# A change to a kernel

A Trainium2 kernel in raw Bass. Each change is traced through the code before it is run; then its result is given, and at the end why.

## The inputs

From the reference program:

~~~python
kernel_name = 'mk_cond_resid_d4_seqx_r4_03d825'
~~~

The reference program's inputs, by name, type and shape:

~~~text
x: float32 [64, 64, 512]
itok_B_1_198: int32 [64]
itok_B_0_7: int32 [64]
itok_B_0_6: int32 [64]
itok_B_0_3: int32 [64]
L0_cond_weights: float32 [200, 64, 64]
L1_cond_weights: float32 [8, 64, 64]
L2_cond_W: float32 [512, 512]
L2_cond_A: float32 [8, 16, 512]
L2_cond_Bm: float32 [8, 512, 16]
L2_cond_scalings: float32 [8]
L3_cond_W_base: float32 [512, 512]
L3_cond_Wt: float32 [512, 512]
L3_cond_A: float32 [4, 16, 512]
L3_cond_B_w: float32 [4, 512, 16]
L3_cond_Wp: float32 [512, 512]
L3_cond_scaling: float32 [4]
~~~

## The kernel

This version passes the check below. Parts that the changes do not touch are left out, as marked.

~~~python
from contextlib import ExitStack
import concourse.bass as bass
from concourse import mybir
F32 = mybir.dt.float32
F32R = mybir.dt.float32r
I32 = mybir.dt.int32
ALU = mybir.AluOpType
ACT = mybir.ActivationFunctionType
ET = mybir.EngineType
NP = 32
KC = 4
NX = 4
NS = 4
# ... lines 14 to 20 stand in the diff
A3T, A2T, B2T, B3T, A2N = 0, 256, 768, 1280, 1536
WA_COLS = 2048
ID, MB, AM, SC2, SC3 = 0, 128, 130, 138, 139
CC_COLS = 140
def build(nc, xT, wa, cc, w2, wbt, wt, wpt, w0t, w1, ivec, ireg, icon, out):
    vd = nc.dram_tensor("v_table", (384, 512), F32).ap()
    with ExitStack() as ctx:
        def sb(name, shape, dt=F32):
            return ctx.enter_context(nc.sbuf_tensor(name, shape, dt))
        X = sb("X", [128, NX, 2, KC, 128])
        XS = sb("XS", [128, NS, KC, 256], F32R)
        FH = sb("FH", [128, KC, 512], F32R)
        FL = sb("FL", [128, KC, 512], F32R)
        TA2 = sb("TA2", [128, 8, 8, 16], F32R)
# ... lines 35 to 47 stand in the diff
        US = sb("US", [128, NU, 2, 128], F32R)
        WA = sb("WA", [128, WA_COLS])
        CC = sb("CC", [128, CC_COLS])
# ... lines 51 to 57 stand in the diff
        AMS = sb("AMS", [128, 8])
        BDM = sb("BDM", [128, 8, 64])
        T3 = sb("T3", [128, 2, 512])
        V2S = sb("V2S", [128, 2, 512], F32R)
        V3S = sb("V3S", [64, 2, 512], F32R)
        IV = sb("IV", [128, 64], I32)
        IC = sb("IC", [128, 2], I32)
        IX = sb("IX", [128, 64], I32)
# ... lines 66 to 81 stand in the diff
        s_g = [sem(f"s_g{i}") for i in range(2)]
        s_vt = sem("s_vt")
        def step(e, name, fn):
            steps[e].append(fn)
            place[e][name] = len(steps[e])
        def after(eng, e, *name):
            eng.wait_ge(done[e], place[e][name])
        def prod(eng, o, pairs):
            for n, (l, r) in enumerate(pairs):
                last = eng.matmul(o, l, r, start=(n == 0), stop=(n == len(pairs) - 1))
            return last
        def twice(ap, n=64):
# ... lines 94 to 101 stand in the diff
                            [(WT[:, k, 128 * c:128 * c + 128], twice(wa_k(A3T, 64, k))) for k in range(KC)])
            return last
        def pe_v3(eng):
            eng.wait_ge(s_in["wpt"], 16)
            return prod(eng, V3B[0:64, :], [(wa_k(B3T, 64, k), WPT[:, k, :]) for k in range(KC)])
        def pe_bp(eng):
# ... lines 108 to 146 stand in the diff
                return eng.matmul(bank[f"M{i % 2}"][:, 0:128], BD0[:, s, :], BD1[:, s, :], start=True, stop=True)
            return f
        def pe_lr1(i):
# ... lines 150 to 157 stand in the diff
                            [(TAP[:, i % NTA, 2 * k:2 * k + 2, :].rearrange("p h n -> p (h n)"),
                              XS[:, i % NS, k, :]) for k in range(KC)])
# ... lines 160 to 167 stand in the diff
                o, s = bank[f"Y{i % 2}"][:, :], i % NS
                for k in range(KC):
# ... lines 170 to 176 stand in the diff
                return eng.matmul(o, US[:, i % NU, 1, :], VP[:, i % NV, :], start=False, stop=True)
            return f
        def pe_left(i):
# ... lines 180 to 185 stand in the diff
                return prod(eng, bank[f"Z{i % 2}"][:, :],
                            [(m[:, 0, :], y[:, 0, :]), (m[:, 0, :], y[:, 1, :]), (m[:, 1, :], y[:, 0, :])])
            return f
        def act_copy(out_, in_, *waits):
            def f(eng):
                for w in waits:
                    w(eng)
                return eng.activation(out_, in_, ACT.Copy)
            return f
        def w_step(e, *name):
            return lambda eng: after(eng, e, *name)
        def w_sem(s, v):
            return lambda eng: eng.wait_ge(s, v)
        def act_vh(dst, src, scale, *waits):
            def f(eng):
                for w in waits:
                    w(eng)
                return eng.activation(dst, src, ACT.Copy, scale=scale)
            return f
        def act_xh(i):
            def f(eng):
                g = i // 2
# ... lines 208 to 213 stand in the diff
            def f(eng):
                after(eng, "pe", "lr1", i)
                if i >= NU:
                    after(eng, "dve", "du", i - NU)
                u = bank[f"U{i % 2}"]
                eng.activation(CU[0:64, i % NU, :], u[64:128, 0:256], ACT.Copy)
                return eng.activation(CU[64:128, i % NU, :], u[0:64, 0:256], ACT.Copy)
            return f
        def act_uh(i):
# ... lines 223 to 229 stand in the diff
                                          scale=CC[:, MB + b:MB + b + 1])
                return last
            return f
        def act_mh(i):
            def f(eng):
                after(eng, "pe", "m", i)
                if i >= NM:
                    after(eng, "pe", "left", i - NM)
                return eng.activation(MS[:, i % NM, 0, :], bank[f"M{i % 2}"][:, 0:128], ACT.Copy)
# ... lines 239 to 245 stand in the diff
            return f
        def act_out(i):
            def f(eng):
                g = i // 2
                after(eng, "pe", "left", i)
                if g >= NO:
                    eng.wait_ge(s_o[g % NO], 16 * (g // NO))
                return eng.activation(OUT[:, g % NO, i % 2, :], bank[f"Z{i % 2}"][:, :], ACT.Copy)
            return f
        def f32(ap):
            return ap.bitcast(F32)
        def minus(dst, src, high, *waits):
            def f(eng):
                for w in waits:
# ... lines 260 to 273 stand in the diff
            eng.tensor_scalar(IX[:, 0:32], IV[:, 0:32], 64.0, None, ALU.mult)
            return eng.tensor_scalar(IX[:, 32:64], IV[:, 32:64], 16.0, None, ALU.mult)
        def dve_idx2(eng):
            after(eng, "dve", "idx")
            for j in range(2):
                t = IX[:, 32 * j:32 * j + 32]
                last = eng.tensor_tensor(t, t, IC[:, j:j + 1].broadcast_to([128, 32]), ALU.add)
            return last
        def dve_w1(eng):
            eng.wait_ge(s_in["w1"], 32)
            eng.wait_ge(s_in["cc"], 16)
            for h in range(2):
                p = slice(64 * h, 64 * h + 64)
                last = eng.tensor_tensor(W1I[p, :, :], W1R[p, :, :],
                                         CC[p, 64 * h:64 * h + 64].rearrange("p (o n) -> p o n", o=1)
                                         .broadcast_to([64, 8, 64]), ALU.add)
            return last
        def dve_ams(eng):
            eng.wait_ge(s_in["cc"], 16)
            return eng.tensor_scalar(AMS[:, :], CC[:, AM:AM + 8], CC[:, SC2:SC2 + 1], None, ALU.mult)
# ... lines 294 to 302 stand in the diff
            def f(eng):
                after(eng, "pe", "a3", k)
                after(eng, "act", "base")
                if k >= 2:
                    after(eng, "dve", "a3l", k - 2)
                    after(eng, "act", "a3h", k - 2)
                return eng.tensor_tensor(T3[:, k % 2, :].rearrange("p (a n) -> p a n", a=8),
                                         A3B[k][:, :].rearrange("p (a n) -> p a n", a=8),
                                         BASE[:, k:k + 1, :].broadcast_to([128, 8, 64]), ALU.add)
            return f
        def dve_vl(dst, src, scale, high, *waits):
            def f(eng):
                for w in waits:
                    w(eng)
                return eng.scalar_tensor_tensor(out=dst, in0=src, scalar=scale, in1=f32(high),
                                                op0=ALU.mult, op1=ALU.subtract)
            return f
        def dve_xl(i):
            def f(eng):
                after(eng, "act", "xh", i)
                return eng.tensor_tensor(XS[:, i % NS, :, 128:256], X[:, (i // 2) % NX, i % 2, :, :],
                                         f32(XS[:, i % NS, :, 0:128]), ALU.subtract)
            return f
        def dve_tap(i, sel):
            def f(eng):
                if i >= NTA:
                    after(eng, "pe", "lr1", i - NTA)
                if i == 0:
                    after(eng, "dve", "a3l", 3)
                    after(eng, "dve", "a2l")
                for b in range(2):
                    a, e = sel[2 * i + b]
                    c = 32 * b
                    eng.tensor_copy(TAP[:, i % NTA, :, c:c + 16],
                                    TA2[:, bass.DynSlice(a, 1), :, :].rearrange("p o k r -> p (o k) r"))
                    last = eng.tensor_copy(TAP[:, i % NTA, :, c + 16:c + 32],
                                           TA3[:, bass.DynSlice(a, 1), bass.DynSlice(e, 1), :, :]
                                           .rearrange("p o q k r -> p (o q k) r"))
                return last
            return f
        def dve_du(i):
            def f(eng):
                after(eng, "act", "cu", i)
                if i >= NU:
                    after(eng, "dve", "uu", i - NU)
                return eng.tensor_tensor(DU[:, i % NU, :], bank[f"U{i % 2}"][:, 0:256], CU[:, i % NU, :], ALU.add)
            return f
        def dve_uu(i):
            def f(eng):
                after(eng, "dve", "du", i)
                if i >= NU:
                    after(eng, "act", "uh", i - NU)
                    after(eng, "dve", "ul", i - NU)
                d = DU[:, i % NU, :]
                return eng.tensor_tensor(UU[:, i % NU, :], d[:, 0:128], d[:, 128:256], ALU.add)
            return f
        def dve_ul(i):
            def f(eng):
                after(eng, "act", "uh", i)
                for b in range(2):
                    c = slice(64 * b, 64 * b + 64)
                    last = eng.scalar_tensor_tensor(out=US[:, i % NU, 1, c], in0=UU[:, i % NU, c],
                                                    scalar=CC[:, MB + b:MB + b + 1],
                                                    in1=f32(US[:, i % NU, 0, c]), op0=ALU.mult, op1=ALU.subtract)
                return last
            return f
        def dve_ml(i):
            return minus(MS[:, i % NM, 1, :], bank[f"M{i % 2}"][:, 0:128], MS[:, i % NM, 0, :],
                         w_step("act", "mh", i))
        def dve_yl(i):
            return minus(YS[:, i % NY, 1, :], bank[f"Y{i % 2}"][:, :], YS[:, i % NY, 0, :],
                         w_step("act", "yh", i))
# ... lines 375 to 387 stand in the diff
                                           ).then_inc(s_g[q % 2], 16)
            return f
        def pool_v(i):
            def f(eng):
                after(eng, "pool", "bd", i // QB)
# ... lines 393 to 399 stand in the diff
            return f
        def pool_bd(q, sel):
            def f(eng):
                if q == 0:
                    after(eng, "pool", "zero")
                    after(eng, "dve", "w1i")
                    eng.wait_ge(s_in["cc"], 16)
                if q >= 2:
                    after(eng, "pe", "m", QB * (q - 1) - 1)
                for g in range(q, min(q + 2, NP // QB)):
                    eng.wait_ge(s_g[g % 2], 16 * QB * (g // 2 + 1))
                for i in range(max(QB * (q - 1), 0), QB * q):
                    eng.wait_ge(s_v[i % NV], 16 * (i // NV + 1))
                for j in range(QB):
                    i = QB * q + j
                    for b in range(2):
                        p, c = slice(64 * b, 64 * b + 64), slice(64 * b, 64 * b + 64)
                        eng.tensor_copy(BD1[p, i % (2 * QB), c],
                                        W1I[p, bass.DynSlice(sel[2 * i + b], 1), :].rearrange("p o n -> p (o n)"))
                r = slice(QB * (q % 2), QB * (q % 2) + QB)
                for b in range(2):
                    p, c = slice(64 * b, 64 * b + 64), slice(64 * b, 64 * b + 64)
                    last = eng.tensor_tensor(BD0[p, r, c], W0G[p, r, :],
                                             CC[p, 64 * b:64 * b + 64].rearrange("p (o n) -> p o n", o=1)
# ... lines 424 to 447 stand in the diff
        def act_a2h(eng):
            eng.wait_ge(s_in["wa"], 16)
            for k in range(KC):
                last = eng.activation(TA2[:, :, 2 * k, :], a2v[:, k, :, :], ACT.Copy)
            return last
        def dve_a2l(eng):
            after(eng, "act", "a2h")
            for k in range(KC):
# ... lines 456 to 480 stand in the diff
                step("act", ("yh", i - 1), act_yh(i - 1))
            if i + 1 < NP:
                step("act", ("uh", i + 1), act_uh(i + 1))
                step("act", ("mh", i + 1), act_mh(i + 1))
            if i >= 2:
# ... lines 486 to 506 stand in the diff
                step("dve", ("t3", k + 2), dve_t3(k + 2))
        selp, seld = {}, {}
        def loads(eng_t, off, count, most):
            return nc.values_load_multi_w_load_instructions(
                IR[0:1, off:off + count], engines=[eng_t], min_val=0, max_val=most,
                skip_runtime_bounds_check_because="rows of the adapter tables, by the reference")[1]
        def load_ae(g):
            def f(eng):
                a = loads(ET.DVE, 64 + 16 * g, 16, 7)
                e = loads(ET.DVE, 128 + 16 * g, 16, 3)
# ... lines 517 to 536 stand in the diff
            if 1 <= i <= NP:
                step("dve", ("yl", i - 1), dve_yl(i - 1))
            if i + 1 < NP:
                step("dve", ("ul", i + 1), dve_ul(i + 1))
                step("dve", ("ml", i + 1), dve_ml(i + 1))
            if i + 2 < NP:
                if (i + 2) % 8 == 0:
                    pre[("dve", ("tap", i + 2))] = load_ae((i + 2) // 8)
                step("dve", ("tap", i + 2), dve_tap(i + 2, seld))
            if i + 3 < NP:
                step("dve", ("xl", i + 3), dve_xl(i + 3))
        def load_w1(g):
            def f(eng):
# ... lines 550 to 556 stand in the diff
            if q + 2 < NQ:
                pool.append((None, pool_w0(q + 2)))
            if q + 1 < NQ:
                pool.append((("bd", q + 1), pool_bd(q + 1, selp)))
        n = 0
# ... lines 562 to 568 stand in the diff
                first = pre.get((e, names[n + 1]))
                if first:
                    first(eng)
                fn(eng).then_inc(done[e], 1)
# ... lines 573 to 589 stand in the diff
                eng.dma_start(X[:, g % NX, :, :, :], xT[g]).then_inc(s_x[g % NX], 16)
            def store(g):
                after(eng, "act", "out", 2 * g + 1)
# ... lines 593 to 605 stand in the diff
                if g + NX < NP // 2:
                    load_x(g + NX)
                store(g)
            for s in range(NO):
                eng.wait_ge(s_o[s], 16 * len(range(s, NP // 2, NO)))
        @block.tensor
        def _(eng):
            run("pe", eng)
        @block.scalar
        def _(eng):
            run("act", eng)
        @block.vector
        def _(eng):
# ... lines 619 to 627 stand in the diff
                    last.then_inc(done["pool"], 1)
def kernel(x, itok_B_1_198, itok_B_0_7, itok_B_0_6, itok_B_0_3, L0_cond_weights, L1_cond_weights,
           L2_cond_W, L2_cond_A, L2_cond_Bm, L2_cond_scalings, L3_cond_W_base, L3_cond_Wt, L3_cond_A,
           L3_cond_B_w, L3_cond_Wp, L3_cond_scaling):
    import numpy as np
    import concourse.bacc as bacc
    from concourse.bass_utils import run_bass_kernel_spmd
    f = lambda a: np.asarray(a)
    x = f(x)
    i0, i1, ia, ie = (f(a) for a in (itok_B_1_198, itok_B_0_7, itok_B_0_6, itok_B_0_3))
    def chunks(m):
        n = m.shape[1]
        return m.reshape(4, 128, n).transpose(1, 0, 2).reshape(128, 4 * n)
    a2, b2, a3, b3 = f(L2_cond_A), f(L2_cond_Bm), f(L3_cond_A), f(L3_cond_B_w)
    wa = np.concatenate([
        chunks(a3.transpose(2, 0, 1).reshape(512, 64)),
        chunks(a2.transpose(2, 0, 1).reshape(512, 128)),
        chunks(b2.transpose(1, 0, 2).reshape(512, 128)),
        chunks(b3.transpose(1, 0, 2).reshape(512, 64)),
        a2.reshape(128, 512)], axis=1)
    p = np.arange(128)
    masks = ((p // 32) % 2)[:, None] == np.arange(2)[None, :]
    am = (p // 16)[:, None] == np.arange(8)[None, :]
    sc2 = np.repeat(f(L2_cond_scalings), 16)[:, None]
    sc3 = np.concatenate([np.repeat(f(L3_cond_scaling), 16)] * 2)[:, None]
    cc = np.concatenate([np.eye(128, dtype=np.float32), masks.astype(np.float32), am.astype(np.float32),
                         sc2, sc3], axis=1)
    xT = x.reshape(4096, 512).T.reshape(4, 128, 16, 2, 128).transpose(2, 1, 3, 0, 4)
    layer = (p // 16) % 2
    ivec = np.concatenate([
# ... lines 658 to 660 left out
    icon = np.stack([p % 64, (p // 64) * 192 + layer * 128 + p % 16], axis=1).astype(np.int32)
    ireg = np.concatenate([i1, ia, ie])[None, :]
    arrays = {
        "xT": xT, "wa": wa, "cc": cc,
        "w2": chunks(f(L2_cond_W)), "wbt": chunks(f(L3_cond_W_base).T),
        "wt": chunks(f(L3_cond_Wt)), "wpt": chunks(f(L3_cond_Wp).T),
        "w0t": f(L0_cond_weights).transpose(0, 2, 1).reshape(12800, 64),
        "w1": f(L1_cond_weights).transpose(1, 0, 2),
        "ivec": ivec, "ireg": ireg, "icon": icon,
# ... lines 670 to 675 left out
    for n in ("w2", "wbt", "wt", "wpt"):
# ... lines 677 to 680 left out
~~~

## The check

Each version is built for the chip and then run in the instruction-level simulator with its race detector on. The run must end, and the outputs must be finite and agree with the reference within bounds. A version can fail by a data race, a semaphore race, a deadlock, NaN or inf, wrong values, a read of memory that it has not written, or a refusal by the build. The simulator fills memory that was never written with NaN and refuses most reads of bytes that still belong to an earlier tile. The race detector takes semaphore waits and drains, with what follows from them, as order. Queue order serves between TensorE's matmuls and transposes, except in the row-tile case below; on another engine it does not order a compute instruction's write after an earlier compute instruction's read, whatever the distance. It also counts as data races, when nothing orders them, two engines on one PSUM bank and 32-partition quadrant, reads included; two matmuls from different row tiles of one tiling mode into one bank and quadrant; and two Pool instructions in which different Q7 cores both read or both write the same 16 partitions, the cores being counted from each operand's start partition. A wait on an engine's compute instruction covers its earlier compute instructions. Most reads of SBUF or PSUM bytes last written under another tensor's name are refused, padding included.

## Change 1, to the kernel above

~~~diff
--- before.py
+++ after.py
@@ -14,7 +14,7 @@
 NTA = 4
 NV = 8
 NM = 4
-NY = 3
+NY = 4
 NO = 3
 NU = 2
 QB = 4
@@ -35,13 +35,17 @@
         TA3 = sb("TA3", [128, 8, 4, 8, 16], F32R)
         TAP = sb("TAP", [128, NTA, 8, 64], F32R)
         VP = sb("VP", [128, NV, 512], F32R)
+        G3S = VP[:, :, :].rearrange("p (k h) n -> p k h n", h=2)
         W0G = sb("W0G", [128, 2 * QB, 64])
         BD0 = sb("BD0", [128, 2 * QB, 128])
         BD1 = sb("BD1", [128, 2 * QB, 128])
         W1I = sb("W1I", [128, 8, 64])
         MS = sb("MS", [128, NM, 2, 128], F32R)
         YS = sb("YS", [128, NY, 2, 512], F32R)
+        W2S = YS
         OUT = sb("OUT", [128, NO, 2, 512])
+        WPT = OUT[:, 0:2, :, :].rearrange("p a b n -> p (a b) n")
+        B2S = sb("B2S", [128, KC, 2, 128], F32R)
         CU = sb("CU", [128, NU, 256])
         DU = sb("DU", [128, NU, 256])
         UU = sb("UU", [128, NU, 128])
@@ -51,7 +55,6 @@
         W2 = sb("W2", [128, KC, 512])
         G3 = sb("G3", [128, KC, 512])
         WT = sb("WT", [128, KC, 512])
-        WPT = sb("WPT", [128, KC, 512])
         W1R = sb("W1R", [128, 8, 64])
         PT = sb("PT", [128, KC, 64])
         BASE = sb("BASE", [128, KC, 64])
@@ -66,16 +69,18 @@
         IR = sb("IR", [1, 192], I32)
         bank = {n: ctx.enter_context(nc.psum_tensor(n, [128, 512], F32))
                 for n in ("Y0", "Y1", "Z0", "Z1", "U0", "U1", "M0", "M1")}
-        PTB, BASEB, BPB = bank["U0"], bank["U1"], bank["M0"]
-        V3B, V2B = bank["Z0"], bank["Z1"]
-        A3B = [bank[n] for n in ("M1", "M0", "U0", "U1")]
+        PTB, BASEB, BPB = bank["U0"], bank["U0"], bank["M0"]
+        V3B, V2B = bank["U1"], bank["M1"]
+        A3B = [bank[n] for n in ("M0", "M1", "U1", "Z0")]
         FB = [bank[n] for n in ("Y0", "Y1", "Z0", "Z1")]
         def sem(name):
             return ctx.enter_context(nc.semaphore(name))
         done = {e: sem(f"s_{e}") for e in ("pe", "act", "dve", "pool")}
         place = {e: {} for e in done}
         steps = {e: [] for e in done}
-        s_in = {n: sem(f"s_{n}") for n in ("ix", "cc", "wa", "wt", "wpt", "w2", "wbt", "w1")}
+        s_in = {n: sem(f"s_{n}") for n in ("ix", "cc", "wa", "wt", "wpt", "w1")}
+        s_w2 = [sem(f"s_w2{k}") for k in range(KC)]
+        s_wbt = [sem(f"s_wbt{k}") for k in range(KC)]
         s_x = [sem(f"s_x{i}") for i in range(NX)]
         s_o = [sem(f"s_o{i}") for i in range(NO)]
         s_v = [sem(f"s_v{i}") for i in range(NV)]
@@ -94,8 +99,22 @@
             return ap.rearrange("p (o n) -> p o n", o=1).broadcast_to([128, 2, n])
         def wa_k(at, n, k):
             return WA[:, at + n * k:at + n * (k + 1)]
+        def pe_f(k):
+            def f(eng):
+                after(eng, "dve", "w2l", k)
+                after(eng, "pool", "g3l", k)
+                for c in range(KC):
+                    t = slice(128 * c, 128 * c + 128)
+                    for n, (l, r) in enumerate(((0, 0), (0, 1), (1, 0))):
+                        last = eng.matmul(FB[c][:, :], W2S[:, k, l, t], G3S[:, k, r, :],
+                                          start=(k == 0 and n == 0), stop=(k == KC - 1 and n == 2))
+                return last
+            return f
+        def pe_v2(eng):
+            after(eng, "dve", "b2l")
+            return prod(eng, V2B[:, :], [(B2S[:, k, l, :], G3S[:, k, r, :])
+                                         for k in range(KC) for l, r in ((0, 0), (0, 1), (1, 0))])
         def pe_pt(eng):
-            eng.wait_ge(s_in["wa"], 16)
             eng.wait_ge(s_in["wt"], 16)
             for c in range(KC):
                 last = prod(eng, PTB[:, 128 * c:128 * c + 128],
@@ -108,39 +127,27 @@
             after(eng, "act", "pt")
             return prod(eng, BPB[:, 0:128], [(wa_k(B2T, 128, k), twice(PT[:, k, :])) for k in range(KC)])
         def pe_base(eng):
-            after(eng, "dve", "g2")
             for c in range(KC):
                 last = prod(eng, BASEB[:, 128 * c:128 * c + 128],
                             [(W2[:, k, 128 * c:128 * c + 128], twice(PT[:, k, :])) for k in range(KC)])
             return last
-        def pe_v2(eng):
-            after(eng, "dve", "g3")
-            return prod(eng, V2B[:, :], [(wa_k(B2T, 128, k), G3[:, k, :]) for k in range(KC)])
         def pe_a3(k):
             def f(eng):
                 after(eng, "dve", "bdm")
+                if k == 1:
+                    after(eng, "dve", "v2l")
                 if k == 2:
-                    after(eng, "act", "pt")
+                    after(eng, "dve", "v3l")
                 if k == 3:
-                    after(eng, "act", "base")
+                    after(eng, "dve", "fl", 2)
                 return eng.matmul(A3B[k][:, :], WA[:, A2N + 128 * k:A2N + 128 * k + 128],
                                   BDM[:, :, :].rearrange("p a n -> p (a n)"), start=True, stop=True)
             return f
-        def pe_f(c):
-            def f(eng):
-                if c == 2:
-                    after(eng, "dve", "v3l")
-                if c == 3:
-                    after(eng, "dve", "v2l")
-                return prod(eng, FB[c][:, :], [(W2[:, k, 128 * c:128 * c + 128], G3[:, k, :]) for k in range(KC)])
-            return f
         def pe_m(i):
             def f(eng):
                 after(eng, "pool", "bd", i // QB)
-                if i == 0:
-                    after(eng, "dve", "a3l", 1)
-                elif i == 1:
-                    after(eng, "dve", "a3l", 0)
+                if i < 2:
+                    after(eng, "dve", "t3", i)
                 else:
                     after(eng, "dve", "ml", i - 2)
                 s = i % (2 * QB)
@@ -150,8 +157,10 @@
             def f(eng):
                 after(eng, "dve", "xl", i)
                 after(eng, "dve", "tap", i)
-                if i < 2:
-                    after(eng, "dve", "a3l", 2 + i)
+                if i == 0:
+                    after(eng, "act", "base")
+                elif i == 1:
+                    after(eng, "dve", "t3", 2)
                 else:
                     after(eng, "dve", "du", i - 2)
                 return prod(eng, bank[f"U{i % 2}"][:, 0:256],
@@ -160,8 +169,8 @@
             return f
         def pe_main(i):
             def f(eng):
+                after(eng, "dve", "xl", i)
                 if i < 2:
-                    after(eng, "dve", "fl", i)
                     after(eng, "dve", "fl", 3)
                 else:
                     after(eng, "dve", "yl", i - 2)
@@ -170,7 +179,12 @@
                     hi, lo = XS[:, s, k, 0:128], XS[:, s, k, 128:256]
                     eng.matmul(o, hi, FH[:, k, :], start=(k == 0), stop=False)
                     eng.matmul(o, hi, FL[:, k, :], start=False, stop=False)
-                    eng.matmul(o, lo, FH[:, k, :], start=False, stop=False)
+                    last = eng.matmul(o, lo, FH[:, k, :], start=False, stop=False)
+                return last
+            return f
+        def pe_lr2(i):
+            def f(eng):
+                o = bank[f"Y{i % 2}"][:, :]
                 after(eng, "dve", "ul", i)
                 eng.wait_ge(s_v[i % NV], 16 * (i // NV + 1))
                 eng.matmul(o, US[:, i % NU, 0, :], VP[:, i % NV, :], start=False, stop=False)
@@ -180,6 +194,8 @@
             def f(eng):
                 after(eng, "dve", "yl", i)
                 after(eng, "dve", "ml", i)
+                if i == 0:
+                    after(eng, "dve", "t3", 3)
                 if i >= 2:
                     after(eng, "act", "out", i - 2)
                 m, y = MS[:, i % NM, :, :], YS[:, i % NY, :, :]
@@ -208,6 +224,7 @@
                 eng.wait_ge(s_x[g % NX], 16 * (g // NX + 1))
                 if i >= NS:
                     after(eng, "pe", "main", i - NS)
+                    after(eng, "pe", "lr1", i - NS)
                 return eng.activation(XS[:, i % NS, :, 0:128], X[:, g % NX, i % 2, :, :], ACT.Copy)
             return f
         def act_cu(i):
@@ -223,7 +240,7 @@
             def f(eng):
                 after(eng, "dve", "uu", i)
                 if i >= NU:
-                    after(eng, "pe", "main", i - NU)
+                    after(eng, "pe", "lr2", i - NU)
                 for b in range(2):
                     c = slice(64 * b, 64 * b + 64)
                     last = eng.activation(US[:, i % NU, 0, c], UU[:, i % NU, c], ACT.Copy,
@@ -239,7 +256,7 @@
             return f
         def act_yh(i):
             def f(eng):
-                after(eng, "pe", "main", i)
+                after(eng, "pe", "lr2", i)
                 if i >= NY:
                     after(eng, "pe", "left", i - NY)
                 return eng.activation(YS[:, i % NY, 0, :], bank[f"Y{i % 2}"][:, :], ACT.Copy)
@@ -260,14 +277,12 @@
                     w(eng)
                 return eng.tensor_tensor(dst, src, f32(high), ALU.subtract)
             return f
-        def plus_identity(t, s):
+        def plus_identity(t, s, k):
             def f(eng):
                 eng.wait_ge(s_in["cc"], 16)
                 eng.wait_ge(s, 16)
-                for k in range(KC):
-                    d = t[:, k, 128 * k:128 * k + 128]
-                    last = eng.tensor_tensor(d, d, CC[:, ID:ID + 128], ALU.add)
-                return last
+                d = t[:, k, 128 * k:128 * k + 128]
+                return eng.tensor_tensor(d, d, CC[:, ID:ID + 128], ALU.add)
             return f
         def dve_idx(eng):
             eng.wait_ge(s_in["ix"], 48)
@@ -294,9 +309,10 @@
         def dve_bdm(eng):
             after(eng, "pe", "bp")
             after(eng, "dve", "ams")
-            for a in range(8):
-                last = eng.tensor_scalar(BDM[:, a, :], BPB[:, 0:64], AMS[:, a:a + 1], None, ALU.mult)
-            return last
+            return eng.tensor_tensor(BDM[:, :, :],
+                                     BPB[:, 0:64].rearrange("p (o n) -> p o n", o=1).broadcast_to([128, 8, 64]),
+                                     AMS[:, :].rearrange("p (a o) -> p a o", o=1).broadcast_to([128, 8, 64]),
+                                     ALU.mult)
         def ta3(k, h):
             return TA3[:, :, :, 2 * k + h, :].rearrange("p a e r -> p (a e) r")
         def dve_t3(k):
@@ -375,13 +391,15 @@
         def pool_zero(eng):
             eng.memset(BD0[:, :, :], 0.0)
             return eng.memset(BD1[:, :, :], 0.0)
-        def pool_w0(q):
+        def pool_g3l(k):
+            return minus(G3S[:, k, 1, :], G3[:, k, :], G3S[:, k, 0, :], w_step("act", "g3h", k))
+        def pool_w0(q, least=0, most=QB):
             def f(eng):
                 if q == 0:
                     after(eng, "dve", "idx2")
                 if q >= 2:
                     after(eng, "pool", "bd", q - 2)
-                for j in range(QB):
+                for j in range(least, most):
                     i = QB * q + j
                     eng.indirect_dma_start(out=W0G[:, i % (2 * QB), :], out_offset=None, in_=w0t,
                                            in_offset=bass.IndirectOffsetOnAxis(ap=IX[:, i:i + 1], axis=0)
@@ -393,7 +411,7 @@
                 if i == 0:
                     eng.wait_ge(s_vt, 64)
                 if i >= NV:
-                    after(eng, "pe", "main", i - NV)
+                    after(eng, "pe", "lr2", i - NV)
                 eng.indirect_dma_start(out=f32(VP[:, i % NV, :]), out_offset=None, in_=vd,
                                        in_offset=bass.IndirectOffsetOnAxis(ap=IX[:, 32 + i:33 + i], axis=0)
                                        ).then_inc(s_v[i % NV], 16)
@@ -424,24 +442,30 @@
                                              .broadcast_to([64, QB, 64]), ALU.add)
                 return last
             return f
+        for k in range(KC):
+            step("pe", ("f", k), pe_f(k))
+        step("pe", ("v2",), pe_v2)
         step("pe", ("pt",), pe_pt)
         step("pe", ("v3",), pe_v3)
         step("pe", ("bp",), pe_bp)
         step("pe", ("base",), pe_base)
-        step("pe", ("v2",), pe_v2)
         for k in range(KC):
             step("pe", ("a3", k), pe_a3(k))
-        for c in range(KC):
-            step("pe", ("f", c), pe_f(c))
-        step("pe", ("m", 0), pe_m(0))
+        for i in range(2):
+            step("pe", ("m", i), pe_m(i))
+        step("pe", ("main", 0), pe_main(0))
         step("pe", ("lr1", 0), pe_lr1(0))
-        for i in range(NP):
+        step("pe", ("lr1", 1), pe_lr1(1))
+        step("pe", ("main", 1), pe_main(1))
+        step("pe", ("lr2", 0), pe_lr2(0))
+        for i in range(1, NP):
             if i + 1 < NP:
                 step("pe", ("lr1", i + 1), pe_lr1(i + 1))
                 step("pe", ("m", i + 1), pe_m(i + 1))
-            step("pe", ("main", i), pe_main(i))
-            if i:
-                step("pe", ("left", i - 1), pe_left(i - 1))
+            if i > 1:
+                step("pe", ("main", i), pe_main(i))
+            step("pe", ("lr2", i), pe_lr2(i))
+            step("pe", ("left", i - 1), pe_left(i - 1))
         step("pe", ("left", NP - 1), pe_left(NP - 1))
         sc2, sc3 = CC[:, SC2:SC2 + 1], CC[0:64, SC3:SC3 + 1]
         a2v = WA[:, A2T:A2T + 512].rearrange("p (k a r) -> p k a r", k=KC, a=8)
@@ -456,25 +480,34 @@
                 last = eng.tensor_tensor(TA2[:, :, 2 * k + 1, :], a2v[:, k, :, :], f32(TA2[:, :, 2 * k, :]),
                                          ALU.subtract)
             return last
+        b2v = WA[:, B2T:B2T + 512].rearrange("p (k n) -> p k n", k=KC)
+        for k in range(KC):
+            step("act", ("w2h", k), act_copy(W2S[:, k, 0, :], W2[:, k, :], w_step("dve", "g2", k)))
+            step("act", ("g3h", k), act_copy(G3S[:, k, 0, :], G3[:, k, :], w_step("dve", "g3", k)))
+        step("act", ("b2h",), act_copy(B2S[:, :, 0, :], b2v, w_sem(s_in["wa"], 16)))
         step("act", ("a2h",), act_a2h)
+        step("act", ("xh", 0), act_xh(0))
+        for c in range(KC):
+            step("act", ("fh", c), act_copy(FH[:, c, :], FB[c][:, :], w_step("pe", "f", KC - 1)))
+        step("act", ("v2h",), act_vh(V2S[:, 0, :], V2B[:, :], sc2, w_step("pe", "v2"), w_sem(s_in["cc"], 16)))
+        step("act", ("xh", 1), act_xh(1))
         step("act", ("pt",), act_copy(PT[:, :, :], PTB[:, :].rearrange("p (k n) -> p k n", k=KC)[:, :, 0:64],
                                       w_step("pe", "pt")))
-        step("act", ("v3h",), act_vh(V3S[:, 0, :], V3B[0:64, :], sc3, w_step("pe", "v3"), w_sem(s_in["cc"], 16)))
+        step("act", ("v3h",), act_vh(V3S[:, 0, :], V3B[0:64, :], sc3, w_step("pe", "v3")))
+        step("act", ("xh", 2), act_xh(2))
         step("act", ("base",), act_copy(BASE[:, :, :], BASEB[:, :].rearrange("p (k n) -> p k n", k=KC)[:, :, 0:64],
                                         w_step("pe", "base")))
-        step("act", ("v2h",), act_vh(V2S[:, 0, :], V2B[:, :], sc2, w_step("pe", "v2")))
         for k in range(KC):
             step("act", ("a3h", k), act_copy(ta3(k, 0), T3[:, k % 2, :].rearrange("p (c r) -> p c r", r=16),
                                              w_step("dve", "t3", k)))
-        step("act", ("xh", 0), act_xh(0))
-        for c in range(KC):
-            step("act", ("fh", c), act_copy(FH[:, c, :], FB[c][:, :], w_step("pe", "f", c)))
-        step("act", ("xh", 1), act_xh(1))
-        step("act", ("mh", 0), act_mh(0))
-        step("act", ("cu", 0), act_cu(0))
-        step("act", ("xh", 2), act_xh(2))
-        step("act", ("uh", 0), act_uh(0))
-        for i in range(NP + 2):
+        for i in range(2):
+            step("act", ("mh", i), act_mh(i))
+        step("act", ("xh", 3), act_xh(3))
+        for i in range(2):
+            step("act", ("cu", i), act_cu(i))
+        for i in range(2):
+            step("act", ("uh", i), act_uh(i))
+        for i in range(1, NP + 2):
             if i + 1 < NP:
                 step("act", ("cu", i + 1), act_cu(i + 1))
             if 1 <= i <= NP:
@@ -486,21 +519,28 @@
                 step("act", ("out", i - 2), act_out(i - 2))
             if i + 3 < NP:
                 step("act", ("xh", i + 3), act_xh(i + 3))
-        step("dve", ("idx",), dve_idx)
-        step("dve", ("idx2",), dve_idx2)
+        for k in range(KC):
+            step("dve", ("g2", k), plus_identity(W2, s_w2[k], k))
+            step("dve", ("g3", k), plus_identity(G3, s_wbt[k], k))
+            if k == 0:
+                step("dve", ("idx",), dve_idx)
+                step("dve", ("idx2",), dve_idx2)
+            step("dve", ("w2l", k), minus(W2S[:, k, 1, :], W2[:, k, :], W2S[:, k, 0, :], w_step("act", "w2h", k)))
+        step("dve", ("b2l",), minus(B2S[:, :, 1, :], b2v, B2S[:, :, 0, :], w_step("act", "b2h")))
+        step("dve", ("ams",), dve_ams)
         step("dve", ("w1i",), dve_w1)
-        step("dve", ("ams",), dve_ams)
+        step("dve", ("xl", 0), dve_xl(0))
+        for c in range(KC):
+            step("dve", ("fl", c), minus(FL[:, c, :], FB[c][:, :], FH[:, c, :], w_step("act", "fh", c)))
+        step("dve", ("v2l",), dve_vl(V2S[:, 1, :], V2B[:, :], sc2, V2S[:, 0, :], w_step("act", "v2h")))
+        step("dve", ("xl", 1), dve_xl(1))
         step("dve", ("a2l",), dve_a2l)
-        step("dve", ("g2",), plus_identity(W2, s_in["w2"]))
-        step("dve", ("g3",), plus_identity(G3, s_in["wbt"]))
         step("dve", ("v3l",), dve_vl(V3S[:, 1, :], V3B[0:64, :], sc3, V3S[:, 0, :], w_step("act", "v3h")))
         step("dve", ("bdm",), dve_bdm)
-        step("dve", ("v2l",), dve_vl(V2S[:, 1, :], V2B[:, :], sc2, V2S[:, 0, :], w_step("act", "v2h")))
+        step("dve", ("xl", 2), dve_xl(2))
         step("dve", ("t3", 0), dve_t3(0))
+        step("dve", ("t3", 1), dve_t3(1))
         for k in range(KC):
-            if k + 1 < KC:
-                if k + 1 < 2:
-                    step("dve", ("t3", k + 1), dve_t3(k + 1))
             step("dve", ("a3l", k), minus(ta3(k, 1), T3[:, k % 2, :].rearrange("p (c r) -> p c r", r=16),
                                           ta3(k, 0), w_step("act", "a3h", k)))
             if k + 2 < KC:
@@ -517,20 +557,19 @@
                 for b in range(16):
                     seld[16 * g + b] = (a[b], e[b])
             return f
-        step("dve", ("xl", 0), dve_xl(0))
-        pre = {}
-        pre[("dve", ("tap", 0))] = load_ae(0)
-        step("dve", ("tap", 0), dve_tap(0, seld))
-        for c in range(KC):
-            step("dve", ("fl", c), minus(FL[:, c, :], FB[c][:, :], FH[:, c, :], w_step("act", "fh", c)))
-        step("dve", ("xl", 1), dve_xl(1))
-        step("dve", ("tap", 1), dve_tap(1, seld))
-        step("dve", ("ml", 0), dve_ml(0))
-        step("dve", ("du", 0), dve_du(0))
-        step("dve", ("uu", 0), dve_uu(0))
-        step("dve", ("ul", 0), dve_ul(0))
-        step("dve", ("xl", 2), dve_xl(2))
-        for i in range(NP + 1):
+        pre = {("dve", ("idx",)): load_ae(0)}
+        for i in range(2):
+            step("dve", ("tap", i), dve_tap(i, seld))
+        for i in range(2):
+            step("dve", ("ml", i), dve_ml(i))
+        for i in range(2):
+            step("dve", ("du", i), dve_du(i))
+            step("dve", ("uu", i), dve_uu(i))
+        step("dve", ("tap", 2), dve_tap(2, seld))
+        for i in range(2):
+            step("dve", ("ul", i), dve_ul(i))
+        step("dve", ("xl", 3), dve_xl(3))
+        for i in range(1, NP + 1):
             if i + 1 < NP:
                 step("dve", ("du", i + 1), dve_du(i + 1))
                 step("dve", ("uu", i + 1), dve_uu(i + 1))
@@ -550,7 +589,10 @@
                 for b, v in enumerate(loads(ET.Pool, 32 * g, 32, 7)):
                     selp[32 * g + b] = v
             return f
-        pool = [("zero", pool_zero), (None, pool_w0(0)), (None, pool_w0(1)), (("bd", 0), pool_bd(0, selp))]
+        pool = [(("zero",), pool_zero), (("g3l", 0), pool_g3l(0)), (None, pool_w0(0, 0, 1)),
+                (("g3l", 1), pool_g3l(1)), (None, pool_w0(0, 1, 2)), (("g3l", 2), pool_g3l(2)),
+                (None, pool_w0(0, 2, 3)), (("g3l", 3), pool_g3l(3)), (None, pool_w0(0, 3, 4)),
+                (None, pool_w0(1)), (("bd", 0), pool_bd(0, selp))]
         NQ = NP // QB
         for q in range(NQ):
             pool += [(None, pool_v(QB * q + j)) for j in range(QB)]
@@ -562,7 +604,7 @@
         for name, _ in pool:
             if name is not None:
                 n += 1
-                place["pool"][name if isinstance(name, tuple) else (name,)] = n
+                place["pool"][name] = n
         def run(e, eng):
             names = {v: k for k, v in place[e].items()}
             for n, fn in enumerate(steps[e]):
@@ -573,17 +615,18 @@
         block = ctx.enter_context(nc.Block())
         @block.sync
         def _(eng):
-            eng.dma_start(IV[:, :], ivec).then_inc(s_in["ix"], 16)
-            eng.dma_start(IC[:, :], icon).then_inc(s_in["ix"], 16)
-            eng.dma_start(IR[:, :], ireg).then_inc(s_in["ix"], 16)
+            for k in range(KC):
+                eng.dma_start(W2[:, k, :], w2[:, k, :]).then_inc(s_w2[k], 16)
+                eng.dma_start(G3[:, k, :], wbt[:, k, :]).then_inc(s_wbt[k], 16)
+                if k == 0:
+                    eng.dma_start(CC[:, :], cc).then_inc(s_in["cc"], 16)
+                    eng.dma_start(IV[:, :], ivec).then_inc(s_in["ix"], 16)
+                    eng.dma_start(IC[:, :], icon).then_inc(s_in["ix"], 16)
+                    eng.dma_start(IR[:, :], ireg).then_inc(s_in["ix"], 16)
             eng.dma_start(WA[:, :], wa).then_inc(s_in["wa"], 16)
-            eng.dma_start(WT[:, :, :], wt).then_inc(s_in["wt"], 16)
-            eng.dma_start(CC[:, :], cc).then_inc(s_in["cc"], 16)
-            eng.dma_start(WPT[:, :, :], wpt).then_inc(s_in["wpt"], 16)
-            eng.dma_start(W2[:, :, :], w2).then_inc(s_in["w2"], 16)
-            eng.dma_start(G3[:, :, :], wbt).then_inc(s_in["wbt"], 16)
             for h in range(2):
                 eng.dma_start(W1R[64 * h:64 * h + 64, :, :], w1).then_inc(s_in["w1"], 16)
+            eng.dma_start(WT[:, :, :], wt).then_inc(s_in["wt"], 16)
             def load_x(g):
                 if g >= NX:
                     after(eng, "dve", "xl", 2 * (g - NX) + 1)
@@ -593,13 +636,14 @@
                 eng.dma_start(out[256 * g:256 * g + 256, :].rearrange("(j p) n -> p j n", p=128),
                               OUT[:, g % NO, :, :]).then_inc(s_o[g % NO], 16)
             load_x(0)
+            eng.dma_start(WPT[:, :, :], wpt).then_inc(s_in["wpt"], 16)
             load_x(1)
+            after(eng, "dve", "v2l")
+            for h in range(2):
+                eng.dma_start(vd[192 * h:192 * h + 128, :], f32(V2S[:, h, :])).then_inc(s_vt, 16)
             after(eng, "dve", "v3l")
             for h in range(2):
                 eng.dma_start(vd[192 * h + 128:192 * h + 192, :], f32(V3S[:, h, :])).then_inc(s_vt, 16)
-            after(eng, "dve", "v2l")
-            for h in range(2):
-                eng.dma_start(vd[192 * h:192 * h + 128, :], f32(V2S[:, h, :])).then_inc(s_vt, 16)
             for g in range(2, NX):
                 load_x(g)
             for g in range(NP // 2):
@@ -619,9 +663,9 @@
             run("dve", eng)
         @block.gpsimd
         def _(eng):
-            eng.wait_ge(s_in["ix"], 48)
             for name, fn in pool:
-                if name is not None and name != "zero" and name[1] % 4 == 0:
+                if name is not None and name[0] == "bd" and name[1] % 4 == 0:
+                    eng.wait_ge(s_in["ix"], 48)
                     load_w1(name[1] // 4)(eng)
                 last = fn(eng)
                 if name is not None:
~~~

### Trace

1. Hunks in order.
 - NY 3→4. G3S views VP, W2S is YS, WPT views OUT, B2S is new, and the old WPT tensor goes.
 - Banks: BASEB→U0, V3B→U1, V2B→M1, A3B→M0,M1,U1,Z0. s_w2 and s_wbt become per-k lists.
 - pe_f runs k-outer with F32R hi/lo pairs, and pe_v2 uses B2S. pe_pt loses its "wa" wait, and pe_base loses "g2".
 - Waits in pe_a3, pe_m, pe_lr1, pe_main and pe_left change, and lr2 is split off main. act_uh, act_yh and pool_v retarget, and act_xh gains a wait on lr1.
 - plus_identity works per k, and dve_bdm becomes one broadcast op. pool_g3l is new, and pool_w0 is split.
 - PE, ACT, DVE and Pool step lists are reordered. `load_ae(0)` moves from ("tap", 0) to ("idx",).
 - Sync DMA order changes. The Pool wait on s_ix moves to just before load_w1.

2. Space per partition. YS grows by 2*512*4 = 4096 bytes, B2S adds 4*2*128*4 = 4096, and the old WPT frees 4*512*4 = 8192. The net is zero. The aliases are views of the same named tensors, so no read crosses names.

3. Is VP overwritten while G3S is still read? pool_v(0) has `eng.wait_ge(s_vt, 64)`. All four table stores come after DVE v2l and v3l; v2l follows act v2h, which waits on pe v2, the last G3S reader. The Pool's own read in g3l precedes pe f, so it is covered. Slots 1..7 follow on the same queue. W2S in YS is first overwritten by yh(0) after `after(eng, "pe", "lr2", i)`, which lies behind all f steps on PE. WPT in OUT is read by v3, and out(0) waits on left 0. All three hold.

4. PSUM reuse.
 - U0: pt is written, act pt reads it, and bp waits on act pt before base on the same queue. lr1(0) waits on act base.
 - M0: bp is read by bdm, a3(0) waits on bdm, and m(0) waits on t3 0.
 - M1: v2h, then v2l; a3(1) waits on v2l, and m(1) on t3 1.
 - U1: a3(2) waits on v3l, and lr1(1) on t3 2.
 - Z0: a3(3) waits on fl 2, and left(0) on t3 3. Y0, Y1 and Z1 are covered by fl 3.
 - In pe_f the four groups sit in four different banks, each with one start at k=0, n=0, so the Trainium skill's rule that a first matmul clears bits over its own bank leaves them independent.

5. Removed waits on PE. Does pe_pt read WA without a wait? PE v2 comes earlier with `after(eng, "dve", "b2l")`, and b2l follows b2h, which waits on wa. pe_base reads W2, and f(3) already waited on w2l 3, which follows all of g2. Both close.

6. bdm operands: BPB is the single PSUM input and AMS is in SBUF; both have shape [128,8,64] after broadcast. The g3l operands are all SBUF, which the Pool engine may access.

7. Counts on Pool: zero=1, g3l 0..3 = 2..5, bd 0 = 6. Names are tuples throughout, and `after(eng, "pool", "zero")` looks up ("zero",). pool_w0(0) waits on idx2, which follows s_ix 48. Before load_w1(0), `eng.wait_ge(s_in["ix"], 48)` stands explicitly.

8. The moved DVE load: `pre = {("dve", ("idx",)): load_ae(0)}`. Who orders the read of IR after its DMA? In run:
 `first = pre.get((e, names[n + 1]))`, `first(eng)`, then `fn(eng).then_inc(done[e], 1)`.
 So load_ae(0) is emitted before the body of dve_idx. Its body begins directly with `a = loads(ET.DVE, 64 + 16 * g, 16, 7)`, then e, and has no wait. The wait `eng.wait_ge(s_in["ix"], 48)` is the first line of dve_idx, so it comes after these loads.

9. Do the earlier DVE steps cover it? n=0 is g2 0, which waits on cc ≥16 and s_w2[0] ≥16. n=1 is g3 0, which waits on cc and s_wbt[0]. n=2 is idx. The sync queue issues W2[0], G3[0], CC, IV, IC, IR. IR is three DMAs behind CC, and nothing DVE has waited on follows IR's completion. The Trainium skill's DMA page says completion is not FIFO per issuing engine, and even FIFO would not help here, because IR is issued after everything that was awaited. Previously the load sat at tap 0, far behind idx and its wait of 48. No semaphore or drain now orders DVE's reads of `IR[0:1, 64:80]` and `IR[0:1, 128:144]` against the DMA write.

10. What shows first? The read races with the write of IR on every schedule in the detector's sense. On a chip, if the loads run before the bytes land, the registers can hold whatever bytes stood in `IR` before, and bad DynSlice indices appear only later, at tap 0. That consequence is later than the unordered pair itself. Whether the loads helper adds a wait of its own is not printed; its explicit arguments show none, and the Pool side takes care to wait by hand before the same helper.

11. Main loop, first trips. PE: main 0, lr1 0, lr1 1, main 1, lr2 0. ACT: cu 0, cu 1, uh 0, uh 1. DVE: du and uu 0, 1, tap 2, ul 0, 1, xl 3. lr2 0 needs ul 0 and s_v[0]=16; pool_v(0) needs bd 0 and s_vt 64, both upstream. At i=1: lr1 2 needs xl 2, tap 2 and du 0, all earlier; left 0 needs yl 0, after yh 0, after lr2 0. There is no cycle. At i=16: uh 17 waits on lr2 15, issued in PE trip 15; xh 19 waits on main 15 and lr1 15. At the end, i=31 runs lr2 31 and left 30, then left 31. This closes as well.

12. Start of the chain: DVE w2l 0 needs act w2h 0, which needs g2 0; act g3h 0 needs g3 0; Pool g3l 0 follows. WPT's DMA comes after load_x(0) without a wait. No deadlock appears.

13. Weighing: aliases, banks and order all hold, with one exception. The DVE register loads of IR stand ahead of the wait on s_ix, and no prior wait implies it. The expected report is a data race on IR between the sync DMA write and the DVE read; on a chip, garbage indices leading to an out-of-bounds access would be the second candidate.

Verdict before the run: it fails with a data race (chance of passing: 12 in 100).

### Result

The version failed with a data race.

~~~text
RaceCondition: Single-core race (core 0)
READ(IR) without proper synchronization with prior op WRITE(IR) that updates s_ix to 48, but this READ only waited on s_ix >= 0. The prior op is SDMA packets on HWDGE queue of SP (qSPDynamicHW) engines 0 (#5 on engine 0).
Prior Instruction I-57 :  SP DMACopy out=[dt.int32@IR_set:[[192, 1], [1, 192]]] in=[dt.int32@ireg_set:[[192, 1], [1, 192]]] queue=qSPDynamicHW mode=Copy oob_is_err=True cce_op=AluOpType.bypass single_packet=False ant_dge_precooked=True  update:S[s_ix]+=16
Current Instruction I-2070 : DVE TensorLoad out=[R[DVE_tmp_load_IR_2054], R[DVE_tmp_load_IR_2055], R[DVE_tmp_load_IR_2056], R[DVE_tmp_load_IR_2057], R[DVE_tmp_load_IR_2058], R[DVE_tmp_load_IR_2059], R[DVE_tmp_load_IR_2060], R[DVE_tmp_load_IR_2061], R[DVE_tmp_load_IR_2062], R[DVE_tmp_load_IR_2063], R[DVE_tmp_load_IR_2064], R[DVE_tmp_load_IR_2065], R[DVE_tmp_load_IR_2066], R[DVE_tmp_load_IR_2067], R[DVE_tmp_load_IR_2068], R[DVE_tmp_load_IR_2069]] in=[dt.int32@IR_set+64:[[192, 1], [1, 16]]] 
Prior Instruction Traceback:
  File 
~~~

## Trying a fix

Steps 8 and 9 found this: I-2070, the DVE load from `IR_set+64`, had waited only for s_ix >= 0, while I-57's write brings it to 48. Keying `load_ae(0)` to `("idx2",)` places it behind the wait of `dve_idx`; the Pool loads already wait.

~~~diff
--- before.py
+++ after.py
@@ -558,5 +558,5 @@
                     seld[16 * g + b] = (a[b], e[b])
             return f
-        pre = {("dve", ("idx",)): load_ae(0)}
+        pre = {("dve", ("idx2",)): load_ae(0)}
         for i in range(2):
             step("dve", ("tap", i), dve_tap(i, seld))
~~~

In `run`, `dve_idx` with its wait for 48 is now emitted before both register loads, so the whole of IR has landed, and the indices are still ready long before tap 0. No semaphore count, step number or space total moves. The remaining risk is a second fault in the aliases, banks or reordered steps that the early stop hid; steps 3, 4, 11 and 12 hold on a recount, so a pass is likely. Chance of passing: 87 in 100.

The patched version failed with a data race.

~~~text
RaceCondition: Serialization hazard (Pool instruction with Q7 core 4 reading SBUF partitions 64-79 then Pool instruction with Q7 core 0 reading SBUF partitions 64-79): the earlier instruction is Pool instruction #14 and engine Pool is only synchronized with Pool instructions through #6 when the current instruction issues; two Q7 cores both reading, or both writing, the same 16 SBUF partitions at the same time can corrupt data and hang the Pool engine (seen on trn2 hardware). Make the Pool engine wait for the earlier instruction's completion before it issues the current one.
Earlier instruction:
I-4113 :  PL TensorTensor wait:S[s_act]>=8 out=[dt.float32r@VP_set+3584:[[4096, 128], [1, 512]]] in=[dt.float32@G3_set+1536:[[2048, 128], [1, 512]], dt.float32@VP_set+3072:[[4096, 128], [1, 512]]] op=AluOpType.subtract  update:S[s_pool]++1
Current instruction:
[cut]
~~~

### A second try, on top of the first

The run shows the IR race gone, and another fault that it hid. I-4113 is `pool_g3l(3)`: it reads `G3_set+1536` from partition 0, so Q7 core 4 serves partitions 64-79. The current instruction is cut. The next Pool compute in the list is `pool_bd(0)`, whose copy for b = 1 reads W1I from partition 64 and so gives 64-79 to core 0. Its wait on `"zero"` asks only for Pool count 1, and `"w1i"` does not follow the g3l steps. Adding the g3l steps in front of bd 0 set this off. A repair can make Pool wait for count 5, that of `("g3l", 3)`. That covers zero at count 1 and g3l 0 to 2 too. Later bd steps stand behind this wait and keep one mapping, so one place serves.

~~~diff
--- before.py
+++ after.py
@@ -420,5 +420,5 @@
             def f(eng):
                 if q == 0:
-                    after(eng, "pool", "zero")
+                    after(eng, "pool", "g3l", 3)
                     after(eng, "dve", "w1i")
                     eng.wait_ge(s_in["cc"], 16)
~~~

With the wait on count 5, every full-height Pool read and write has completed before the first half-height copy, and the memsets of BD0 and BD1 are covered as well. g3l 3 needs only act g3h 3, which does not depend on bd 0, so no cycle arises. Pool counts and space stay as they were. What remains is a third fault in the main loop or the aliases, or in the values, none of which a run has yet reached to the end. Chance of passing: 85 in 100.

The patched version passed the check.

The pass bears out both patches together: the `IR` loads and the Pool pair were the faults that the check met. It was not run on a chip. Both cure and keep the change; `bd` 0 gives up overlap with the tail of `g3l` 3. The second wait could instead stand before the first b = 1 copy, beside the one on `"zero"`. The first forecast's "steps 3, 4, 11 and 12 hold" is false for step 3: the `V2S` stores wait for `v2l` alone.

## Why change 1 failed

The rule is in the Trainium skill's DMA page: data has landed only at the full increment, and completion is not FIFO per issuing engine. Before the change the load stood at `("tap", 0)`, behind `idx` and its wait. A chip is exposed too: the registers can hold whatever bytes stood in `IR` before, which `dve_tap` uses as indices (not run on a chip).

For the second fault the rule is the check's: two Pool instructions in which different Q7 cores both read or both write the same 16 partitions need a wait or an explicit drain between them. Before the change only the memsets stood ahead of `bd` 0 as Pool compute, and the wait on `"zero"` covered them.

The trace in hindsight. Steps 8 and 9 decided the first fault: loads emitted before the body of `idx`, and no earlier DVE wait implying the write of `IR`. Step 3 has one false statement, "All four table stores come after DVE v2l and v3l": the two `V2S` stores wait for `v2l` alone, and only the two `V3S` stores for both. Its conclusion stands, since `eng.wait_ge(s_vt, 64)` needs all four at 16 each. The doubt in step 10, whether the unprinted loads helper waits by itself, is settled by the first message: only `s_ix >= 0` had been waited on. The out-of-bounds candidate of step 13 was not reached; the same cure removes its source. Step 13 is false in saying that order holds with one exception, as the first try's run showed, and step 7 checked the counts, the names and the waits for the index loads on Pool, but not which Q7 cores serve which partitions in `g3l` and `bd`.

To carry over. When a register load is hooked in front of a named step, check that a wait for its source DMA's full count, or a wait that implies it, was issued earlier on that engine; a wait inside the hooked step comes too late. When Pool steps are added, check also that a wait or an explicit drain covers them before a later Pool instruction in which a different Q7 core reads, or writes, the same 16 partitions that they do; the cores are counted from each operand's start partition.
